# A change to a kernel

A Trainium2 kernel in raw Bass. Each change is traced through the code before it is run; then its result is given, and at the end why.

## The inputs

From the reference program:

~~~python
kernel_name = 'mk_flamingo_gated_d4_seqx_r8_9c19eb'
~~~

The reference program's inputs, by name, type and shape:

~~~text
x: float32 [8, 128, 128]
ctx_1024: float32 [8, 77, 128]
fside_Bx16xSxS2_0: float32 [8, 16, 128, 77]
fside_SxS2_0: float32 [128, 77]
mask_BxS2_bf0: bool [8, 77]
mask_BxS2_bk1: bool [8, 77]
g_xattn: float32 [4]
g_ffn: float32 [4]
L0_xattn_Wq: float32 [128, 128]
L0_xattn_bq: float32 [128]
L0_xattn_Wk: float32 [128, 128]
L0_xattn_bk: float32 [128]
L0_xattn_Wv: float32 [128, 128]
L0_xattn_bv: float32 [128]
L0_xattn_Wo: float32 [128, 128]
L0_xattn_bo: float32 [128]
L0_ffn_router_w: float32 [128, 7]
L0_ffn_routing_bias: float32 [7]
L0_ffn_shared_gate: float32 [128, 352]
L0_ffn_shared_up: float32 [128, 352]
L0_ffn_shared_down: float32 [352, 128]
L0_ffn_routed_gate: float32 [7, 128, 352]
L0_ffn_routed_up: float32 [7, 128, 352]
L0_ffn_routed_down: float32 [7, 352, 128]
L1_xattn_Wq: float32 [128, 128]
L1_xattn_bq: float32 [128]
L1_xattn_Wk: float32 [128, 128]
L1_xattn_bk: float32 [128]
L1_xattn_Wv: float32 [128, 128]
L1_xattn_bv: float32 [128]
L1_xattn_Wo: float32 [128, 128]
L1_xattn_bo: float32 [128]
L1_ffn_router_w: float32 [128, 8]
L1_ffn_up_w: float32 [7, 128, 512]
L1_ffn_gate_w: float32 [7, 128, 512]
L1_ffn_down_w: float32 [7, 512, 128]
L1_ffn_shared_up_w: float32 [128, 512]
L1_ffn_shared_gate_w: float32 [128, 512]
L1_ffn_shared_down_w: float32 [512, 128]
L2_xattn_ln_gamma: float32 [128]
L2_xattn_ln_beta: float32 [128]
L2_xattn_w_q: float32 [128, 1024]
L2_xattn_w_kv: float32 [128, 2048]
L2_xattn_w_out: float32 [1024, 128]
L2_xattn_b_out: float32 [128]
L2_xattn_gate: float32 [1]
L2_ffn_router_w: float32 [8, 128]
L2_ffn_gate_w: float32 [8, 128, 256]
L2_ffn_gate_b: float32 [8, 256]
L2_ffn_up_w: float32 [8, 128, 256]
L2_ffn_up_b: float32 [8, 256]
L2_ffn_down_w: float32 [8, 256, 128]
L2_ffn_down_b: float32 [8, 128]
L3_xattn_Wq: float32 [128, 512]
L3_xattn_Wkv: float32 [128, 1024]
L3_xattn_Wo: float32 [512, 128]
L3_xattn_ln_x_g: float32 [128]
L3_xattn_ln_x_b: float32 [128]
L3_xattn_ln_l_g: float32 [128]
L3_xattn_ln_l_b: float32 [128]
L3_xattn_ln_o_g: float32 [128]
L3_xattn_ln_o_b: float32 [128]
L3_ffn_W_router: float32 [128, 8]
L3_ffn_b_router: float32 [8]
L3_ffn_W1: float32 [8, 128, 512]
L3_ffn_b1: float32 [8, 512]
L3_ffn_W2: float32 [8, 512, 128]
L3_ffn_b2: float32 [8, 128]
~~~

## The kernel

This version passes the check below. Parts that the changes do not touch are left out, as marked.

~~~python
from contextlib import ExitStack
import concourse.bass as bass
from concourse import mybir
F32 = mybir.dt.float32
BF16 = mybir.dt.bfloat16
F32R = mybir.dt.float32r
U8 = mybir.dt.uint8
ACT = mybir.ActivationFunctionType
ALU = mybir.AluOpType
AX = mybir.AxisListType
B, S, D, SK = 8, 128, 128, 77
SP = SK + 1
T = B * S
HALF = T // 2
E = 8
# ... lines 16 to 24 left out
(BQ0, BK0, BV0, BO0, BQ1, BK1, BV1, BO1, G2, B2, BO2, XG3, XB3, LG3, LB3, OG3, OB3) = range(17)
# ... lines 26 to 31 left out
GX, GF, GATE2, RB0, RB3 = 0, 4, 8, 9, 17
NROW = 25
# ... lines 34 to 51 left out
def build(nc, a, out):
    ctx = ExitStack()
    with ctx:
        def sb(name, shape, dt=F32):
            return ctx.enter_context(nc.sbuf_tensor(name, shape, dt))
# ... lines 57 to 59 left out
        xn = sb("xn", [D, T])
# ... lines 61 to 66 left out
        tg = sb("tg", [128, NROW])
# ... lines 68 to 75 left out
        rw = sb("rw", [D, 4, E])
# ... lines 77 to 89 left out
        sel = sb("sel", [128, E, 128], BF16)
        identb = sb("identb", [128, 128], BF16)
        with ExitStack() as sparse:
# ... lines 93 to 116 left out
            qb = sb_sparse("qb", [128, T], BF16)
            zq = sb_sparse("zq", [128, T], BF16)
            sd = sb_sparse("sd", [128, T])
# ... lines 120 to 124 left out
            fs = sb_sparse("fs", [96, 4, 64])
            f0 = sb_sparse("f0", [32, 4, 64])
# ... lines 127 to 132 stand in the diff
            q1 = sb_dense("q1", [128, T])
            p1 = sb_dense("p1", [128, 2, 16, SP])
            pt1 = sb_dense("pt1", [SK, 4, 512])
            neg1 = sb_dense("neg1", [128, 2, 16], F32R)
            sum1 = sb_dense("sum1", [128, 2, 2, 16])
            bh, bl = (sb_dense(k, [128, B, SP], F32R) for k in ("bh", "bl"))
            o41 = sb_dense("o41", [128, 512])
            wo41 = sb_dense("wo41", [128, 4, 128])
        with ExitStack() as wide:
# ... lines 142 to 144 left out
            qw = sb_wide("qw", [128, 8, T])
# ... lines 146 to 151 left out
            kw3 = kw[:].rearrange("p (c b s) -> p c b s", c=4, s=KEYS[3])
            vw2 = vw[0:SK, :].rearrange("p (b n) -> p b n", b=B)
# ... lines 154 to 161 stand in the diff
        hb = sb("hb", [128, 4, HALF])
        rt = sb("rt", [128, 12, B, E])
        rc = sb("rc", [128, 6, B])
        ps = ctx.enter_context(nc.psum_tensor("ps", [128, 8, 512], F32))
# ... lines 166 to 179 left out
        xh_s, xl_s = sem("xh_s"), sem("xl_s")
        wh_s = sem("wh_s")
        wl_s, wd_s = sem("wl_s"), sem("wd_s")
        hh_s, hl_s = sem("hh_s"), sem("hl_s")
        wf_s = sem("wf_s")
        x_rdy = sem("x_rdy")
        c_ps, sq_s, var_ps, ln_s, rs_s, xn_s, aff_s = (sem(n) for n in ("c_ps", "sq_s", "var_ps", "ln_s", "rs_s", "xn_s", "aff_s"))
        un_ps, ua_s, uv_s = sem("un_ps"), sem("ua_s"), sem("uv_s")
        s_ps, tm_s, lw_s, e_s, sw_s, rc_s, p_s = (sem(n) for n in ("s_ps", "tm_s", "lw_s", "e_s", "sw_s", "rc_s", "p_s"))
        pt_ps, pt_s, vf_ps, va_s, vv_s, pv_ps, ot_s, out_ps, y_s = (sem(n) for n in (
# ... lines 190 to 210 left out
        f1_ps, mx_s, m1_ps, e1_s, su_s, sum_s, pn_s = (sem(n) for n in ("f1_ps", "mx_s", "m1_ps", "e1_s", "su_s", "sum_s", "pn_s"))
# ... lines 212 to 219 left out
        LN = []
# ... lines 221 to 224 left out
        def context():
            for i in range(2):
                LN.append((cxf[:, i * CXH:(i + 1) * CXH], cxnf[:, i * CXH:(i + 1) * CXH], CXH, XG3, XB3))
        def ln_pair(src, dst, g=None, b=None):
            at = len(LN)
            for i in range(2):
                LN.append((src[:, i * HALF:(i + 1) * HALF], dst[:, i * HALF:(i + 1) * HALF], HALF, g, b))
            return at
        LN_A, LN_F, LN_Y, TWICE = [], [], None, set()
        for l in range(4):
            LN_A.append(ln_pair(x, xn, *{2: (G2, B2), 3: (LG3, LB3)}.get(l, ())))
            if l >= 2:
# ... lines 237 to 246 stand in the diff
            if LN[u][3] is None:
                eng.wait_ge(xn_s, u + 1)
            else:
                eng.wait_ge(aff_s, AFF[u + 1])
# ... lines 251 to 279 left out
        def _(sp):
# ... lines 281 to 301 left out
            for h in range(2):
                sp.wait_ge(x_rdy, 15 + h)
                sp.dma_start(out[:, h * HALF:(h + 1) * HALF], x[:, h * HALF:(h + 1) * HALF]).then_inc(out_s, 16)
            sp.wait_ge(out_s, 32)
        @block.tensor
        def _(pe):
            def layernorm_centers(u0, ready=lambda i: None):
                for u in (u0, u0 + 1):
                    src, _, n, _, _ = LN[u]
                    ready(u - u0)
                    pe.matmul(ps[:, ln_banks(u)[0], 0:n], center, src, start=True, stop=True).then_inc(c_ps, 1)
            def center_unit(u):
                src, _, n, _, _ = LN[u]
                pe.matmul(ps[:, ln_banks(u)[0], 0:n], center, src, start=True, stop=True).then_inc(c_ps, 1)
            def spread_unit(u):
                n = LN[u][2]
                pe.wait_ge(sq_s, u + 1)
                pe.matmul(ps[:, ln_banks(u)[1], 0:n], mean, sq[:, u % 2, 0:n], start=True, stop=True).then_inc(var_ps, 1)
            def layernorm_spreads(u0):
                for u in (u0, u0 + 1):
                    n = LN[u][2]
                    pe.wait_ge(sq_s, u + 1)
                    pe.matmul(ps[:, ln_banks(u)[1], 0:n], mean, sq[:, u % 2, 0:n], start=True, stop=True).then_inc(var_ps, 1)
# ... lines 325 to 330 stand in the diff
                elif r == 1:
# ... lines 332 to 370 left out
            def scores(l, b):
# ... lines 372 to 375 left out
                pe.wait_ge(lw_s, n)
# ... lines 377 to 416 left out
            def weigh(l, b):
# ... lines 418 to 421 left out
                for h in range(HEADS[l]):
                    a, c = h % 2, h // 2
                    if l == 2:
                        if h % 4 == 0:
                            pe.wait_ge(pt_s, 4 * n + h // 4 + 1)
                        if h == 0:
                            pe.wait_ge(y_s, 2 * B + 1 + n)
# ... lines 429 to 454 left out
            def attention_wide(l):
                pe.wait_ge(ld_wa[l], 16)
                context_unit(l, 0)
                layernorm_centers(LN_A[l], lambda i: pe.wait_ge(x_rdy, 4 * l - 1 + i))
# ... lines 459 to 471 left out
                for b in range(B):
# ... lines 473 to 476 left out
                    if b:
# ... lines 478 to 488 stand in the diff
                pe.wait_ge(ld_wa[0], 16)
# ... lines 490 to 503 left out
            def sparse_queries():
                for h in range(2):
                    ln_done(pe, LN_A[0] + h)
                    pe.wait_ge(kall_s, h + 1)
                    pe.matmul(ps[:, 6 + h, :], wa[0][:, 0:128], xn[:, h * HALF:h * HALF + HALF], start=True, stop=True).then_inc(qall_ps, 1)
# ... lines 509 to 515 left out
            def spreads_of_scores():
# ... lines 517 to 522 left out
                for h in range(2):
                    pe.wait_ge(zq_s, h + 1)
                    pe.matmul(ps[:, 6 + h, :], same[:], zq[:, h * HALF:h * HALF + HALF], start=True, stop=True).then_inc(r2_ps, 1)
# ... lines 526 to 675 left out
            def dense_queries():
                for h in range(2):
                    ln_done(pe, LN_A[1] + h)
                    pe.wait_ge(k1_s, h + 1)
                    pe.matmul(ps[:, 6 + h, :], wa[1][:, 0:128], xn[:, h * HALF:h * HALF + HALF], start=True, stop=True).then_inc(q1_ps, 1)
            def dense_scores(b, h):
# ... lines 682 to 684 left out
                if b:
                    pe.wait_ge(e1_s, 2 * b - 1 + h)
# ... lines 687 to 720 left out
            def dense_project(b):
                pe.wait_ge(o41_s, b + 1)
                pe.wait_ge(wo1_s, 1)
                pe.wait_ge(y_s, 1 + B + b)
# ... lines 725 to 727 left out
            def attention_dense():
# ... lines 729 to 734 left out
                for b in range(1, B + 1):
                    if b < B:
                        dense_scores(b, 0)
                    dense_turn(b - 1, 0)
                    dense_turn(b - 1, 1)
# ... lines 740 to 752 stand in the diff
                    pe.wait_ge(ld_wa[0], 16)
                    attention_sparse()
# ... lines 755 to 757 left out
                    return
                attention_wide(l)
# ... lines 760 to 766 stand in the diff
                def spread(j, b):
                    pe.wait_ge(cbs_s, 4 * j + (2 * E * l + b + 1))
                    j, b = (j + b // 4, b % 4) if isinstance(j, int) else (j, b)
                    e = 2 * j + b // 2
                    w = sel[:, e, :] if isinstance(e, int) else sel[:, bass.ds(e, 1), :].rearrange("p a n -> p (a n)")
                    pe.matmul(ps[:, 6 + b % 2, :], w, cT3[:, b % 2 * HALF:b % 2 * HALF + HALF], start=True, stop=True).then_inc(cb_ps, 1)
                def gate_up(j, k):
                    p, h, c = place(k)
                    if k % (2 * n) == 0:
                        pe.wait_ge(wl_s, 2 * j + (E * l + k // (2 * n) + 1))
                    if k == n and isinstance(j, int) and j == 0:
                        pe.wait_ge(xl_s, 2 * l + 2)
                    pe.wait_ge(h_s, j * NU + (U0[l] + k + 1))
                    hs = slice(h * HALF, h * HALF + HALF)
                    for q in range(2 if GATED[l] else 1):
                        ws = slice(q * up + c * 128, q * up + c * 128 + 128)
                        o = ps[:, 2 * q + k % 2, :]
                        pe.matmul(o, Wh[p][:, ws], xh[:, hs], start=True, stop=False)
                        pe.matmul(o, Wh[p][:, ws], xl[:, hs], start=False, stop=False)
                        m = pe.matmul(o, Wl[p][:, ws], xh[:, hs], start=False, stop=True)
                    m.then_inc(gu_ps, 1)
# ... lines 788 to 805 left out
                def step(j, i, last=False):
# ... lines 807 to 809 left out
                    if k < NU or not last:
                        gate_up(j, k)
                    if i < NU or not last:
# ... lines 813 to 825 stand in the diff
                c3b = ps[:, 5, :].bitcast(BF16)
                for t in range(B):
                    m = pe.transpose(c3b[0:32, t * 128:t * 128 + 128], c3[:, t, :], identb[:])
# ... lines 829 to 840 left out
            for l in range(4):
# ... lines 842 to 845 left out
                elif l == 1:
# ... lines 847 to 856 stand in the diff
            def layernorm_squares(u0):
                for u in (u0, u0 + 1):
                    n = LN[u][2]
                    act.wait_ge(c_ps, u + 1)
                    act.activation(sq[:, u % 2, 0:n], ps[:, ln_banks(u)[0], 0:n], ACT.Square).then_inc(sq_s, 1)
            def layernorm(u0):
                layernorm_squares(u0)
                layernorm_rest(u0)
            def square_unit(u):
                n = LN[u][2]
                act.wait_ge(c_ps, u + 1)
                act.activation(sq[:, u % 2, 0:n], ps[:, ln_banks(u)[0], 0:n], ACT.Square).then_inc(sq_s, 1)
            def root_unit(u):
                n = LN[u][2]
                act.wait_ge(var_ps, u + 1)
                scale, bias = (1.0 + EPS, eps2) if u in TWICE else (1.0, eps)
                act.activation(lnv[:, u % 2, 0:n], ps[:, ln_banks(u)[1], 0:n], ACT.Ln, scale=scale, bias=bias[:, 0:1]).then_inc(ln_s, 1)
                act.wait_ge(ln_s, u + 1)
                act.activation(rstd[:, u % 2, 0:n], lnv[:, u % 2, 0:n], ACT.Exp, scale=-0.5).then_inc(rs_s, 1)
# ... lines 876 to 878 left out
            def context_unit(l, r):
# ... lines 880 to 892 left out
                act.activation(dst, src, ACT.Copy).then_inc(ua_s, 1)
            def token_unit(l, h, k):
                act.wait_ge(un_ps, UNIT0[l] + SHADOW[l] + 4 * h + k + 1)
                if l == 3 and k < 2:
                    dst = kw3[:, 2 * k:2 * k + 2, 4 * h:4 * h + 4, SK:SK + S]
                    act.activation(dst, ps[:, 6:8, :].rearrange("p i (b s) -> p i b s", s=S), ACT.Copy).then_inc(ua_s, 1)
                else:
                    c = 2 * k if l == 2 else 2 * (k - 2)
                    act.activation(qw[:, c:c + 2, h * HALF:h * HALF + HALF], ps[:, 6:8, :], ACT.Copy, scale=QSCALE[l]).then_inc(ua_s, 1)
            def gap_unit(l):
                act.wait_ge(un_ps, UNIT0[l] + GAP[l] + 1)
                if l == 2:
                    act.activation(vw2[:, 2, :], ps[0:SK, 6:8, :], ACT.Copy).then_inc(ua_s, 1)
                else:
                    act.activation(vl3[:, 0:2, :], ps[:, 6:8, :], ACT.Copy).then_inc(ua_s, 1)
            def late_values(l, b):
                act.wait_ge(vf_ps, LATE0[l] + LATE[l] * b + 1)
                if l == 2:
                    act.activation(vw2[:, b + AHEAD[l], 0:512], ps[0:SK, 7, :], ACT.Copy).then_inc(va_s, 1)
                else:
                    act.activation(vl3[:, b + AHEAD[l], :], ps[:, 6, :], ACT.Copy).then_inc(va_s, 1)
            def exps(l, b):
                n, W_ = B * (l - 2) + b, HEADS[l] * KEYS[l]
                act.wait_ge(lw_s, n + 1)
                act.activation(pw[:, b % 3, 0:W_], pw[:, b % 3, 0:W_], ACT.Exp).then_inc(e_s, 1)
            def turned(l, b, k):
                n, rows = B * (l - 2) + b, (S if l == 3 and k % 2 else SK)
                act.wait_ge(pt_ps, 4 * n + k + 1)
                act.wait_ge(pv_ps, parts_of(l, b))
                act.activation(pt[0:rows, k * 512:k * 512 + 512], ps[0:rows, 4 + k % 2, :], ACT.Copy).then_inc(pt_s, 1)
            def projected(l, b):
                act.wait_ge(out_ps, B * (l - 2) + b + 1)
                if l < 3:
# ... lines 926 to 931 stand in the diff
                layernorm_rest(LN_A[l])
# ... lines 933 to 941 left out
                for b in range(B):
                    turned(l, b, 0)
                    turned(l, b, 1)
                    if b:
# ... lines 946 to 957 stand in the diff
                for h in range(2):
# ... lines 959 to 961 left out
            def sparse_guess(h):
                act.wait_ge(r2_s, h + 1)
                half = sd[:, h * HALF:h * HALF + HALF]
                act.activation(half, half, ACT.Ln, scale=8 ** -0.5 / SK, bias=tiny[:, 0:1]).then_inc(gl_s, 1)
                act.wait_ge(gl_s, h + 1)
                act.activation(half, half, ACT.Exp, scale=0.5).then_inc(ge_s, 1)
                act.wait_ge(ge_s, h + 1)
                act.activation(half, half, ACT.Identity, bias=shift[:, 0:1]).then_inc(gd_s, 1)
            def sparse_queries():
                act.wait_ge(kt_ps, 1)
                act.activation(kt[:, 0:4, :], ps[0:SK, 2, :], ACT.Copy).then_inc(kta_s, 1)
                for h in range(2):
                    act.wait_ge(qall_ps, h + 1)
                    act.activation(qall[:, h * HALF:h * HALF + HALF], ps[:, 6 + h, :], ACT.Identity, bias=v1(BQ0)).then_inc(qall_s, 1)
                    act.activation(qb[:, h * HALF:h * HALF + HALF], ps[:, 6 + h, :], ACT.Identity, bias=v1(BQ0)).then_inc(qb_s, 1)
                sparse_guess(0)
                for h in range(2):
                    act.wait_ge(vall_ps, h + 1)
                    act.activation(vall[:, 4 * h:4 * h + 4, :], ps[0:SK, 4 + h, :], ACT.Copy).then_inc(vall_s, 1)
# ... lines 981 to 1007 left out
            def sparse_projected(b):
                act.wait_ge(op_ps, b + 1)
                act.activation(y[:, b * S:b * S + S], ps[:, 7, 0:128], ACT.Identity, bias=v1(BO0)).then_inc(y_s, 1)
# ... lines 1011 to 1047 left out
            def dense_inputs():
# ... lines 1049 to 1053 left out
                act.activation(bh[:], bias1[:], ACT.Copy).then_inc(bh_s, 1)
            def dense_queries():
                for h in range(2):
                    act.wait_ge(q1_ps, h + 1)
                    act.activation(q1[:, h * HALF:h * HALF + HALF], ps[:, 6 + h, :], ACT.Identity, bias=v1(BQ1)).then_inc(q1_s, 1)
            def dense_exp(b, h):
# ... lines 1060 to 1062 left out
                act.activation(p1[:, b % 2, 8 * h:8 * h + 8, :].rearrange("p (u h) s -> p u (h s)", u=2), ps[:, 2 * h:2 * h + 2, 0:4 * SP],
                               ACT.Exp).then_inc(e1_s, 1)
            def dense_turned(b, g):
# ... lines 1066 to 1068 left out
                act.activation(pt1[:, g, :], ps[0:SK, 4, :], ACT.Copy).then_inc(ta1_s, 1)
# ... lines 1070 to 1074 left out
            def dense_projected(b):
                act.wait_ge(op1_ps, b + 1)
                act.activation(y[:, b * S:b * S + S], ps[:, 7, 0:128], ACT.Identity, bias=v1(BO1)).then_inc(y_s, 1)
            def attention_dense():
# ... lines 1079 to 1081 left out
                for b in range(1, B + 1):
                    if b >= 2:
                        dense_weighed(b - 2)
# ... lines 1085 to 1096 stand in the diff
                    attention_sparse()
                    return
                if l == 1:
                    attention_dense()
                    return
# ... lines 1102 to 1111 stand in the diff
                    act.preload_act_table(ACT.Silu)
                NU = 4 * n
# ... lines 1114 to 1136 left out
                def high(j, i):
# ... lines 1138 to 1142 left out
                    act.activation(hh[:, i % 4, :], hb[:, i % 4, :], ACT.Copy).then_inc(hh_s, 1)
                def shares(j, b):
                    act.wait_ge(cb_ps, 4 * j + (2 * E * l + b + 1))
                    act.wait_ge(t_sum, 4 * j + (2 * E * l + b + 1))
                    act.activation(cbs[:, b % 2, :], ps[:, 6 + b % 2, :], ACT.Copy).then_inc(cbs_s, 1)
# ... lines 1148 to 1163 left out
            act.activation(tg[:], row[:], ACT.Tanh).then_inc(tanh_s, 1)
            act.wait_ge(init_v, 8)
            for l in range(4):
# ... lines 1167 to 1171 left out
                elif l == 1:
                    layernorm_squares(LN_A[1])
# ... lines 1174 to 1183 stand in the diff
            g.sem_inc(dn_ps, 4)
            g.sem_inc(h_s, 2)
# ... lines 1186 to 1189 left out
            g.sem_inc(y_s, 1)
            def wide_shares(l, b):
# ... lines 1192 to 1194 left out
                g.tensor_tensor(P, P, col[:, b % 3, 2, 0:h].unsqueeze(2).to_broadcast([128, h, nk]), ALU.mult).then_inc(p_s, 1)
# ... lines 1196 to 1211 left out
            def sparse_guess(b):
# ... lines 1213 to 1216 left out
                g.tensor_tensor(gm[:, b % 4, :, :], sd[:, b * S:b * S + S].unsqueeze(1).to_broadcast([128, 4, 128]),
                                pick1.unsqueeze(2).to_broadcast([128, 4, 128]), ALU.mult).then_inc(gm_s, 1)
            def tables():
                g.wait_ge(ld_t, 16 * len(TABLES))
                g.memset(bias1[:, :, SK:SP], NEG)
                g.tensor_scalar(bias1[:, :, 0:SK], pad[:], NEG, None, ALU.mult).then_inc(tab_s, 1)
                g.wait_ge(tab_s, 1)
                g.tensor_tensor(bias1[:, :, 0:SK], bias1[:, :, 0:SK], fside[:].unsqueeze(1).to_broadcast([128, B, SK]), ALU.add).then_inc(tab_s, 1)
                g.tensor_scalar(mrow[:], keep[0:1], -1.0, MASKED, ALU.add, ALU.mult).then_inc(tab_s, 1)
            def sparse_queries(b):
# ... lines 1227 to 1230 left out
                g.tensor_tensor(qm[:, b % 4, :, :], qall[:, b * S:b * S + S].unsqueeze(1).to_broadcast([128, 4, 128]),
                                picks.unsqueeze(2).to_broadcast([128, 4, 128]), ALU.mult).then_inc(qm_s, 1)
            def dense_keys():
                for b in range(B):
# ... lines 1235 to 1237 left out
                    g.tensor_tensor(km1[:, b, :, 0:SK], k1[:, b, :].unsqueeze(1).to_broadcast([128, 4, SK]),
                                    picks.unsqueeze(2).to_broadcast([128, 4, SK]), ALU.mult).then_inc(km1_s, 1)
                    if b == 0:
                        g.wait_ge(ld_wa[1], 16)
                        g.tensor_tensor(wo41[:], wa[1][:, 384:512].unsqueeze(1).to_broadcast([128, 4, 128]),
                                        pick1.unsqueeze(2).to_broadcast([128, 4, 128]), ALU.mult).then_inc(wo1_s, 1)
            def dense_shares(b, h):
# ... lines 1245 to 1247 left out
                g.tensor_tensor(P, P, sum1[:, b % 2, 1, heads].unsqueeze(2).to_broadcast([128, 8, SP]), ALU.mult).then_inc(pn_s, 1)
            def split_weights(l, p, j):
# ... lines 1250 to 1252 left out
                for k, (c0, c1, done) in enumerate(((0, up, wl_s), (up, up + n * 128, wd_s))):
# ... lines 1254 to 1267 left out
                    g.tensor_tensor(l_, w_, h_.bitcast(F32), ALU.subtract).then_inc(done, 1)
                    if not isinstance(j, int):
                        gather(l, j * 4 + (2 * p + k - 4), k)
            def gather(l, b, h):
                g.wait_ge(t_sum, b + (2 * E * l + 3))
# ... lines 1273 to 1279 stand in the diff
                    for p in range(2):
                        split_weights(l, p, j)
# ... lines 1282 to 1288 left out
            g.tensor_tensor(wo4[:], wa[0][:, 384:512].unsqueeze(1).to_broadcast([128, 4, 128]),
                            pick1.unsqueeze(2).to_broadcast([128, 4, 128]), ALU.mult).then_inc(wo4_s, 1)
# ... lines 1291 to 1315 left out
        def _(v):
# ... lines 1317 to 1337 left out
            def ln_unit(u):
                _, dst, n, g, b = LN[u]
                v.wait_ge(rs_s, u + 1)
                v.tensor_tensor(dst, ps[:, ln_banks(u)[0], 0:n], rstd[:, u % 2, 0:n], ALU.mult).then_inc(xn_s, 1)
# ... lines 1342 to 1347 stand in the diff
            def context_unit(l, r):
# ... lines 1349 to 1362 left out
            def token_unit(l, h, k):
                v.wait_ge(un_ps, UNIT0[l] + SHADOW[l] + 4 * h + k + 1)
                if l == 3 and k < 2:
                    dst = kw3[:, 2 * k:2 * k + 2, 4 * h:4 * h + 4, SK:SK + S]
                    v.tensor_copy(dst, ps[:, 4:6, :].rearrange("p i (b s) -> p i b s", s=S)).then_inc(uv_s, 1)
                else:
                    c = 2 * k if l == 2 else 2 * (k - 2)
                    v.tensor_scalar(qw[:, c:c + 2, h * HALF:h * HALF + HALF], ps[:, 4:6, :], QSCALE[l], None, ALU.mult).then_inc(uv_s, 1)
            def wide_lower(l, b):
# ... lines 1372 to 1381 left out
                v.tensor_tensor(P4, S4, top.unsqueeze(3).to_broadcast(view), ALU.subtract).then_inc(lw_s, 1)
            def wide_sums(l, b):
# ... lines 1384 to 1387 left out
                v.tensor_reduce(col[:, b % 3, 1, 0:h], pw[:, b % 3, 0:h * nk].rearrange("p (h s) -> p h s", s=nk), AX.X, ALU.add).then_inc(sw_s, 1)
# ... lines 1389 to 1399 left out
            def attention_wide(l):
                context_unit(l, 1)
                layernorm(LN_A[l])
# ... lines 1403 to 1411 left out
                for b in range(B):
                    if b + 1 < B:
                        wide_sums(l, b + 1)
                    if b + 2 < B:
# ... lines 1416 to 1422 stand in the diff
                v.wait_ge(kv_s, 1)
                v.tensor_scalar(ksum[:], ksum[:], -1.0 / SK, None, ALU.mult).then_inc(kv_s, 1)
                v.wait_ge(kv_s, 2)
                v.tensor_tensor(kc[:], kall[:], ksum[:].unsqueeze(2).to_broadcast([128, B, SK]), ALU.add).then_inc(kc_s, 1)
            def same_heads():
                v.tensor_scalar(same[:].rearrange("p (h d) -> p h d", d=8), hmask.unsqueeze(2).to_broadcast([128, 16, 8]), 0.0, None, ALU.is_gt)
            def sparse_guess():
                v.wait_ge(kt_ps, 2)
                v.tensor_copy(kt[:, 4:8, :], ps[0:SK, 3, :]).then_inc(ktv_s, 1)
                for h in range(2):
                    v.wait_ge(cc_ps, h + 1)
                    v.tensor_tensor(cm[:, 4 * h:4 * h + 4, :].rearrange("p b (h d) -> p b h d", d=8), ps[:, h, :].rearrange("p (b h d) -> p b h d", b=4, d=8),
                                    hmask.unsqueeze(1).unsqueeze(3).to_broadcast([128, 4, 16, 8]), ALU.mult).then_inc(cm_s, 1)
                for h in range(2):
                    hs = slice(h * HALF, h * HALF + HALF)
                    v.wait_ge(cq_ps, h + 1)
                    v.wait_ge(qall_s, h + 1)
                    v.tensor_tensor(zq[:, hs], ps[:, 2 + h, :], qall[:, hs], ALU.mult).then_inc(zq_s, 1)
                    v.wait_ge(r2_ps, h + 1)
                    v.tensor_scalar(sd[:, hs], ps[:, 6 + h, :], 0.0, None, ALU.max).then_inc(r2_s, 1)
# ... lines 1443 to 1458 left out
            def step_down(b, u, e):
                v.wait_ge(sum_ps[u], EVALS * b + e + 1)
                v.wait_ge(rcp_s[u], EVALS * b + e + 1)
                v.scalar_tensor_tensor(out=dlt[:, u, :], in0=rcp[:, u, :], scalar=MOST[e], in1=ps[:, 4 + u, 0:256], op0=ALU.min, op1=ALU.mult).then_inc(dlt_s[u], 1)
# ... lines 1463 to 1543 left out
            def dense_inputs():
# ... lines 1545 to 1548 left out
                v.tensor_tensor(bl[:], bias1[:], bh[:].bitcast(F32), ALU.subtract).then_inc(bl_s, 1)
# ... lines 1550 to 1556 left out
            def dense_sums(b, h):
                v.wait_ge(e1_s, 2 * b + h + 1)
# ... lines 1559 to 1561 left out
                v.tensor_reduce(sum1[:, b % 2, 0, heads], p1[:, b % 2, heads, :], AX.X, ALU.add).then_inc(su_s, 1)
# ... lines 1563 to 1569 left out
            def attention_dense():
# ... lines 1571 to 1574 left out
                for b in range(1, B + 1):
# ... lines 1576 to 1579 left out
                        dense_top(b, 1)
                    dense_turned(b - 1, 3)
# ... lines 1582 to 1587 stand in the diff
                    return
                if l == 1:
# ... lines 1590 to 1592 left out
            def route(l, between):
# ... lines 1594 to 1604 left out
                def first(values, m, oh):
                    step(v.tensor_tensor(oh, values, spread(m), ALU.is_equal))
                    step(v.tensor_tensor(oh, oh, rv, ALU.mult))
# ... lines 1608 to 1614 stand in the diff
                    if l == 0:
# ... lines 1616 to 1618 left out
                        step(v.tensor_scalar(w1, X, 1.0, None, ALU.add))
# ... lines 1620 to 1622 left out
                else:
                    step(v.tensor_copy(val, logits))
                top(val, m1)
                if l:
                    step(v.tensor_tensor(L, val, spread(m1), ALU.subtract))
# ... lines 1628 to 1656 left out
                step(v.tensor_reduce(s1, w1, AX.X, ALU.add))
                if l == 2:
                    step(v.tensor_scalar(s1, s1, 1e-9, None, ALU.add))
# ... lines 1660 to 1662 left out
                step(v.tensor_tensor(res[:, :, 0:n], w1, spread(r1), ALU.mult))
                parts(l, step)
            def parts(l, step):
                c, r1, r2 = rt[:, 9], rt[:, 10], rt[:, 11]
                step(v.tensor_scalar(c, c, tg[:, GF + l:GF + l + 1], None, ALU.mult))
                step(v.tensor_copy(c3[:, :, 0:E], c))
                step(v.tensor_tensor(r1, c, c3[:, :, 0:E], ALU.subtract))
                step(v.tensor_copy(c3[:, :, E:2 * E], r1))
                step(v.tensor_tensor(r2, r1, c3[:, :, E:2 * E], ALU.subtract))
                step(v.tensor_copy(c3[:, :, 2 * E:3 * E], r2))
                v.sem_inc(c3_s, 1)
                step.end()
# ... lines 1675 to 1684 stand in the diff
                    if i >= NU:
                        j, i = j + 1, i - NU
# ... lines 1687 to 1691 left out
                    if l == 2:
# ... lines 1693 to 1696 left out
                        v.scalar_tensor_tensor(out=hb[:, i % 4, :], in0=up, scalar=ub, in1=gs[:, i % 2, :],
                                               op0=ALU.add, op1=ALU.mult).then_inc(h_s, 1)
                    else:
                        v.tensor_tensor(hb[:, i % 4, :], up, gs[:, i % 2, :], ALU.mult).then_inc(h_s, 1)
                def low(j, i):
# ... lines 1702 to 1713 left out
                    v.tensor_tensor(hl[:, i % 4, :], hb[:, i % 4, :], hh[:, i % 4, :].bitcast(F32), ALU.subtract).then_inc(hl_s, 1)
                def combine(j, b):
# ... lines 1716 to 1719 left out
                    if l < 2:
                        v.tensor_tensor(tt[:, h, :], ps[:, 4 + h, :], cbs[:, h, :], ALU.mult).then_inc(t_sum, 1)
                    else:
# ... lines 1723 to 1726 left out
                        v.scalar_tensor_tensor(out=tt[:, h, :], in0=ps[:, 4 + h, :], scalar=db, in1=cbs[:, h, :],
                                               op0=ALU.add, op1=ALU.mult).then_inc(t_sum, 1)
                def update(h):
                    v.wait_ge(t_sum, 2 * E * l + 2 * E + h + 1)
                    v.wait_ge(pa_s, 2 * (E - 1) * (l + 1) + h + 1)
                    xs = x[:, h * HALF:h * HALF + HALF]
                    v.tensor_tensor(xs, xs, tt[:, h, :], ALU.add).then_inc(x_rdy, 1)
                def step(j, i, last=False):
# ... lines 1735 to 1739 left out
                    if i >= 2 and (i - n - 1) % n == 0 and b >= 0:
                        combine(j, b)
                        if last and b >= 2:
# ... lines 1743 to 1753 stand in the diff
                v.tensor_copy(cT3[0:32, :], ps[0:32, 5, :].bitcast(BF16)).then_inc(ct_s, 1)
                with v.Fori(0, E // 2 - 1) as j:
                    for i in range(2, NU + 2):
# ... lines 1757 to 1770 stand in the diff
            v.memset(eps[:], EPS).then_inc(init_v, 1)
            v.memset(eps2[:], EPS ** 2).then_inc(init_v, 1)
# ... lines 1773 to 1780 left out
            v.tensor_tensor(tg[:, GX + 2:GX + 3], tg[:, GX + 2:GX + 3], tg[:, GATE2:GATE2 + 1], ALU.mult).then_inc(tg_s, 1)
            v.wait_ge(tg_s, 1)
            for l in range(4):
# ... lines 1784 to 1786 left out
                    dense_inputs()
                if l < 2:
# ... lines 1789 to 1799 stand in the diff
    import concourse.bacc as bacc
    from concourse.bass_utils import run_bass_kernel_spmd as run
# ... lines 1802 to 1808 left out
    const[:, CENTER:CENTER + 128] = np.eye(128) - 1.0 / D
    const[:, MEAN:MEAN + 128] = 1.0 / D
# ... lines 1811 to 1817 left out
    sel = np.zeros((128, E, 128), ml_dtypes.bfloat16)
    for e in range(E):
        sel[[e, E + e, 2 * E + e], e] = 1
    identb = np.eye(128).astype(ml_dtypes.bfloat16)
# ... lines 1822 to 1828 left out
    rw = np.stack([np.concatenate([i["L0_ffn_router_w"], np.zeros((D, 1), f)], 1), i["L1_ffn_router_w"], i["L2_ffn_router_w"].T,
# ... lines 1830 to 1871 left out
~~~

## The check

Each version is built for the chip and then run in the instruction-level simulator with its race detector on. The run must end, and the outputs must be finite and agree with the reference within bounds. A version can fail by a data race, a semaphore race, a deadlock, NaN or inf, wrong values, a read of memory that it has not written, or a refusal by the build. The simulator fills memory that was never written with NaN and refuses most reads of bytes that still belong to an earlier tile. The race detector takes semaphore waits and drains, with what follows from them, as order. Queue order serves between TensorE's matmuls and transposes, except in the row-tile case below; on another engine it does not order a compute instruction's write after an earlier compute instruction's read, whatever the distance. It also counts as data races, when nothing orders them, two engines on one PSUM bank and 32-partition quadrant, reads included; two matmuls from different row tiles of one tiling mode into one bank and quadrant; and two Pool instructions in which different Q7 cores both read or both write the same 16 partitions, the cores being counted from each operand's start partition. A wait on an engine's compute instruction covers its earlier compute instructions. Most reads of SBUF or PSUM bytes last written under another tensor's name are refused, padding included.

## Change 1, to the kernel above

~~~diff
--- before.py
+++ after.py
@@ -127,6 +127,7 @@
         with ExitStack() as dense:
             def sb_dense(name, shape, dt=F32):
                 return dense.enter_context(nc.sbuf_tensor(name, shape, dt))
+            sb_dense("apart", [128, 4 * 1536 + 2 * T])
             k1 = sb_dense("k1", [128, B, SK])
             km1 = sb_dense("km1", [128, B, 4, SP])
             v1b = sb_dense("v1b", [SK, B, 128])
@@ -154,8 +155,8 @@
             vc3 = vw[0:SK, 0:4096].rearrange("p (b n) -> p b n", b=B)
             vl3 = vw[:, 4096:8192].rearrange("p (b n) -> p b n", b=B)
         Wh, Wl = ([sb(f"{k}{p}", [128, 1536], F32R) for p in range(2)] for k in ("Wh", "Wl"))
+        xh, xl = (sb(k, [D, T], F32R) for k in ("xh", "xl"))
         hh, hl = (sb(k, [128, 4, HALF], F32R) for k in ("hh", "hl"))
-        xh, xl = (sb(k, [D, T], F32R) for k in ("xh", "xl"))
         gs = sb("gs", [128, 2, HALF])
         cbs = sb("cbs", [128, 2, HALF])
         tt = sb("tt", [128, 2, HALF])
@@ -237,10 +238,17 @@
                 TWICE |= {LN_A[l], LN_A[l] + 1}
             if l == 0:
                 context()
-            if l == 3:
-                LN_Y = ln_pair(y, y, OG3, OB3)
-            LN_F.append(ln_pair(x, xn))
+            if l < 3:
+                LN_F.append(ln_pair(x, xn))
+        LN_Y = len(LN)
+        LN_F.append(LN_Y + 1)
+        for h in range(2):
+            half = slice(h * HALF, h * HALF + HALF)
+            LN.append((y[:, half], y[:, half], HALF, OG3, OB3))
+            LN.append((x[:, half], xn[:, half], HALF, None, None))
         AFF = [sum(1 for u in LN[:i] if u[3] is not None) for i in range(len(LN) + 1)]
+        def f_unit(l, h):
+            return LN_F[l] + (2 * h if l == 3 else h)
         def ln_banks(u):
             return (u % 2, 2 + u % 2)
         def ln_done(eng, u):
@@ -325,6 +333,9 @@
             def layernorm(u0, ready=lambda i: None):
                 layernorm_centers(u0, ready)
                 layernorm_spreads(u0)
+            def stay_warm(n):
+                for i in range(n):
+                    pe.matmul(ps[:, 4, 0:256], identb[:], sel[:, 0:2, :].rearrange("p a n -> p (a n)"), start=True, stop=True)
             def unit_free(l, r):
                 if r == 0:
                     pe.wait_ge(cbs_s, 2 * E * l + 2)
@@ -478,11 +489,27 @@
                         project(l, b - 1)
                     if l == 2 and late(l, b):
                         late_values(l, b, 0)
+                    if b == B - 2:
+                        pe.wait_ge(lw_s, B * (l - 1))
+                        if l == 3:
+                            pe.wait_ge(y_s, B * 3 + B // 2 + 1)
+                            center_unit(LN_Y)
+                        else:
+                            pe.wait_ge(x_rdy, 4 * l + 1)
+                            center_unit(f_unit(l, 0))
+                    if b == B - 1 and l == 3:
+                        pe.wait_ge(x_rdy, 4 * l + 1)
+                        center_unit(f_unit(l, 0))
                     turn(l, b, 2)
                     turn(l, b, 3)
+                    if b == B - 2:
+                        spread_unit(LN_Y if l == 3 else f_unit(l, 0))
+                    if b == B - 1 and l == 3:
+                        spread_unit(f_unit(l, 0))
                     if late(l, b):
                         late_values(l, b, LATE[l] - 1)
                     weigh(l, b)
+                stay_warm(7)
                 project(l, B - 1)
             def sparse_inputs():
                 pe.wait_ge(ld_cx, 16)
@@ -740,13 +767,20 @@
                     if b < B:
                         dense_scores(b, 1)
                         dense_lower(b, 0)
+                    else:
+                        pe.wait_ge(e1_s, 2 * B)
+                        pe.wait_ge(x_rdy, 5)
+                        center_unit(f_unit(1, 0))
                     dense_turn(b - 1, 2)
                     dense_turn(b - 1, 3)
                     if b < B:
                         dense_lower(b, 1)
+                    else:
+                        spread_unit(f_unit(1, 0))
                     if b >= 2:
                         dense_project(b - 2)
                     dense_values(b - 1)
+                stay_warm(6)
                 dense_project(B - 1)
             def attention(l):
                 if l == 0:
@@ -760,7 +794,7 @@
             def experts(l):
                 n, H = NC[l], NC[l] * 128
                 up, down = H, (2 * H if GATED[l] else H)
-                ln_done(pe, LN_F[l])
+                ln_done(pe, f_unit(l, 0))
                 NU = 4 * n
                 def place(i):
                     return i // (2 * n) % 2, i // n % 2, i % n
@@ -813,13 +847,31 @@
                         down_(j, i)
                 if l == 0:
                     pe.wait_ge(ld_t, 16 * len(TABLES))
-                for t in range(B):
-                    if t == B // 2:
-                        ln_done(pe, LN_F[l] + 1)
-                    m = pe.matmul(ps[:, 7, t * E:t * E + E], xn[:, t * S:t * S + S], rw[:, l, :], start=True, stop=True)
+                def logits(t):
+                    return pe.matmul(ps[:, 6 if l == 1 else 7, t * E:t * E + E], xn[:, t * S:t * S + S], rw[:, l, :], start=True, stop=True)
+                for t in range(B // 2):
+                    logits(t)
+                if l == 3:
+                    pe.wait_ge(y_s, B * 4 + 1)
+                    center_unit(LN_Y + 2)
+                    stay_warm(4)
+                    spread_unit(LN_Y + 2)
+                    stay_warm(18)
+                if l:
+                    pe.wait_ge(x_rdy, 4 * l + 2)
+                    center_unit(f_unit(l, 1))
+                    stay_warm(4)
+                    spread_unit(f_unit(l, 1))
+                    pe.wait_ge(xl_s, 2 * l + 1)
+                    gate_up(0, 0)
+                    stay_warm(4)
+                ln_done(pe, f_unit(l, 1))
+                for t in range(B // 2, B):
+                    m = logits(t)
                 m.then_inc(lg_ps, 1)
-                pe.wait_ge(xl_s, 2 * l + 1)
-                for k in range(3):
+                if l == 0:
+                    pe.wait_ge(xl_s, 1)
+                for k in range(1 if l else 0, 3):
                     gate_up(0, k)
                 step(0, 0)
                 pe.wait_ge(c3_s, l + 1)
@@ -847,10 +899,6 @@
                     dense_inputs()
                     layernorm_spreads(LN_A[1])
                 attention(l)
-                if l == 3:
-                    layernorm(LN_Y, lambda i: pe.wait_ge(y_s, B * 3 + (i + 1) * B // 2 + 1))
-                if l:
-                    layernorm(LN_F[l], lambda i: pe.wait_ge(x_rdy, 4 * l + 1 + i))
                 experts(l)
         @block.scalar
         def _(act):
@@ -926,6 +974,10 @@
                     act.activation(y[:, b * S:b * S + S], ps[:, 6, 0:128], ACT.Identity, bias=v1(BO2)).then_inc(y_s, 1)
                 else:
                     act.activation(y[:, b * S:b * S + S], ps[:, 6, 0:128], ACT.Copy).then_inc(y_s, 1)
+            def high_x(l, h):
+                hs = slice(h * HALF, h * HALF + HALF)
+                ln_done(act, f_unit(l, h))
+                act.activation(xh[:, hs], xn[:, hs], ACT.Copy).then_inc(xh_s, 1)
             def attention_wide(l):
                 layernorm_squares(LN_A[l])
                 context_unit(l, 0)
@@ -946,12 +998,22 @@
                         projected(l, b - 1)
                     if l == 2 and late(l, b):
                         late_values(l, b)
+                    unit = None
+                    if b == B - 2:
+                        unit = LN_Y if l == 3 else f_unit(l, 0)
+                    if b == B - 1 and l == 3:
+                        unit = f_unit(l, 0)
+                    if unit is not None:
+                        square_unit(unit)
                     turned(l, b, 2)
                     turned(l, b, 3)
+                    if unit is not None:
+                        root_unit(unit)
                     if l == 3 and late(l, b):
                         late_values(l, b)
                     if b + 2 < B:
                         exps(l, b + 2)
+                high_x(l, 0)
                 projected(l, B - 1)
             def sparse_inputs():
                 act.wait_ge(ld_vec, 16)
@@ -1085,12 +1147,17 @@
                     dense_turned(b - 1, 0)
                     if b < B:
                         dense_exp(b, 0)
+                    else:
+                        square_unit(f_unit(1, 0))
                     dense_turned(b - 1, 2)
                     if b < B:
                         dense_exp(b, 1)
+                    else:
+                        root_unit(f_unit(1, 0))
                     if b >= 2:
                         dense_projected(b - 2)
                 dense_weighed(B - 1)
+                high_x(1, 0)
                 dense_projected(B - 1)
             def attention(l):
                 if l == 0:
@@ -1102,10 +1169,8 @@
                 attention_wide(l)
             def experts(l):
                 n = NC[l]
-                for h in range(2):
-                    hs = slice(h * HALF, h * HALF + HALF)
-                    ln_done(act, LN_F[l] + h)
-                    act.activation(xh[:, hs], xn[:, hs], ACT.Copy).then_inc(xh_s, 1)
+                for h in range(1 if l else 0, 2):
+                    high_x(l, h)
                 act.wait_ge(rx_in, l + 1)
                 act.activation(rt[:, 1], rt[:, 0], ACT.Exp, scale=-1.0 if l == 0 else 1.0).then_inc(rx_s, 1)
                 if l < 3:
@@ -1174,10 +1239,9 @@
                     dense_inputs()
                     layernorm_rest(LN_A[1])
                 attention(l)
-                if l == 3:
-                    layernorm(LN_Y)
-                if l:
-                    layernorm(LN_F[l])
+                for u in {0: (), 3: (LN_Y + 2, f_unit(3, 1))}.get(l, (f_unit(l, 1),)):
+                    square_unit(u)
+                    root_unit(u)
                 experts(l)
         @block.gpsimd
         def _(g):
@@ -1273,7 +1337,7 @@
                 xs = x[:, h * HALF:h * HALF + HALF]
                 g.tensor_tensor(xs, xs, tt[:, h, :], ALU.add).then_inc(pa_s, 1)
             def split_layer(l):
-                g.wait_ge(y_s, B * (l + 1) + 1)
+                g.wait_ge(y_s, B * l + 2 if l else B + 1)
                 for p in range(2):
                     split_weights(l, p, 0)
                 with g.Fori(1, E // 2) as j:
@@ -1342,6 +1406,18 @@
                 if g is not None:
                     v.wait_ge(xn_s, u + 1)
                     v.tensor_scalar(dst, dst, v1(g), v1(b), ALU.mult, ALU.add).then_inc(aff_s, 1)
+            def residual(l, h):
+                if l < 3:
+                    v.wait_ge(y_s, B * l + (h + 1) * B // 2 + 1)
+                else:
+                    ln_done(v, LN_Y + 2 * h)
+                xs, ys = x[:, h * HALF:h * HALF + HALF], y[:, h * HALF:h * HALF + HALF]
+                v.scalar_tensor_tensor(out=xs, in0=ys, scalar=tg[:, GX + l:GX + l + 1], in1=xs,
+                                       op0=ALU.mult, op1=ALU.add).then_inc(x_rdy, 1)
+            def low_x(l, h):
+                hs = slice(h * HALF, h * HALF + HALF)
+                v.wait_ge(xh_s, 2 * l + h + 1)
+                v.tensor_tensor(xl[:, hs], xn[:, hs], xh[:, hs].bitcast(F32), ALU.subtract).then_inc(xl_s, 1)
             def layernorm(u0):
                 ln_unit(u0)
                 ln_unit(u0 + 1)
@@ -1416,7 +1492,15 @@
                         wide_lower(l, b + 2)
                     if l == 2 and late(l, b):
                         late_values(l, b)
+                    if b == B - 1:
+                        ln_unit(f_unit(l, 0))
                     weighed(l, b)
+                    if b == B - 3 and l == 2:
+                        residual(l, 0)
+                    if b == B - 2 and l == 3:
+                        ln_unit(LN_Y)
+                        residual(l, 0)
+                low_x(l, 0)
             def keys_centered():
                 v.wait_ge(kall_s, 2)
                 v.tensor_reduce(ksum[:], kall[:], AX.X, ALU.add).then_inc(kv_s, 1)
@@ -1582,6 +1666,10 @@
                     if b < B:
                         dense_sums(b, 0)
                         dense_sums(b, 1)
+                    if b == B - 1:
+                        residual(1, 0)
+                ln_unit(f_unit(1, 0))
+                low_x(1, 0)
             def attention(l):
                 if l == 0:
                     attention_sparse()
@@ -1608,7 +1696,7 @@
                     step(v.reduce_max(s2, oh, AX.X))
                     step(v.tensor_tensor(oh, rv, spread(s2), ALU.is_equal))
                 v.wait_ge(lg_ps, l + 1)
-                logits = ps[:, 7, 0:B * E].rearrange("p (t e) -> p t e", e=E)
+                logits = ps[:, 6 if l == 1 else 7, 0:B * E].rearrange("p (t e) -> p t e", e=E)
                 if l in (0, 3):
                     rb = row[:, (RB0 if l == 0 else RB3):][:, 0:E].unsqueeze(1).to_broadcast([128, B, E])
                     step(v.tensor_tensor(rt[:, 0], logits, rb, ALU.add))
@@ -1675,10 +1763,6 @@
             def experts(l):
                 n = NC[l]
                 NU = 4 * n
-                def low_x(h):
-                    hs = slice(h * HALF, h * HALF + HALF)
-                    v.wait_ge(xh_s, 2 * l + h + 1)
-                    v.tensor_tensor(xl[:, hs], xn[:, hs], xh[:, hs].bitcast(F32), ALU.subtract).then_inc(xl_s, 1)
                 def hidden(j, i):
                     if not GATED[l]:
                         return
@@ -1743,11 +1827,12 @@
                             update(b - 2)
                 def between(k):
                     if k == 0:
-                        low_x(1)
+                        low_x(l, 1)
                         hidden(0, 0)
                     else:
                         step(0, 0)
-                low_x(0)
+                if l == 0:
+                    low_x(0, 0)
                 route(l, between)
                 step(0, 1)
                 v.wait_ge(ct_ps, l + 1)
@@ -1757,14 +1842,6 @@
                         step(j, i)
                 for i in range(2, NU + 2):
                     step(E // 2 - 1, i, True)
-            def residual(l, h):
-                if l < 3:
-                    v.wait_ge(y_s, B * l + (h + 1) * B // 2 + 1)
-                else:
-                    ln_done(v, LN_Y + h)
-                xs, ys = x[:, h * HALF:h * HALF + HALF], y[:, h * HALF:h * HALF + HALF]
-                v.scalar_tensor_tensor(out=xs, in0=ys, scalar=tg[:, GX + l:GX + l + 1], in1=xs,
-                                       op0=ALU.mult, op1=ALU.add).then_inc(x_rdy, 1)
             v.memset(c3[:], 0.0).then_inc(init_v, 1)
             v.memset(cT3[:], 0.0).then_inc(init_v, 1)
             v.memset(onerow[:], 1.0).then_inc(init_v, 1)
@@ -1789,11 +1866,10 @@
                     layernorm(LN_A[l])
                 attention(l)
                 if l:
-                    for h in range(2):
-                        if l == 3:
-                            ln_unit(LN_Y + h)
-                        residual(l, h)
-                    layernorm(LN_F[l])
+                    if l == 3:
+                        ln_unit(LN_Y + 2)
+                    residual(l, 1)
+                    ln_unit(f_unit(l, 1))
                 experts(l)
 def kernel(**inputs):
     import numpy as np
~~~

### Trace

1. Hunks in diff order.
   - Dense stack: `apart`, (6144+2048)*4 = 32768 bytes, ahead of k1.
   - `xh, xl` move ahead of `hh, hl`.
   - LN list: layer 3 interleaves y and x halves; adds `f_unit`.
   - PE: adds `stay_warm` (bank 4, identb, sel). Center/spread units go inside the last wide and dense iterations, split logits (bank 6 at l=1) and an early `gate_up(0, 0)` into experts.
   - ACT: adds `high_x`; square/root units inside attention.
   - Pool: `split_layer` waits y_s B*l+2.
   - DVE: residual, low_x, ln_unit move earlier.

2. LN numbering. Appends give A0 0,1; context 2,3; F0 4,5; A1 6,7; F1 8,9; A2 10,11; F2 12,13; A3 14,15; then y0 16, x0 17, y1 18, x1 19. `LN_F.append(LN_Y + 1)` makes f_unit(3,0)=17 and f_unit(3,1)=19. PE centers run 16, 17, 18, 19, and ACT and DVE use the same order, so c_ps, sq_s, var_ps, rs_s and xn_s stay in step.

3. Counts. The out waits on x_rdy 15+h agree with four increments per layer, so residual half h brings 4l+1+h. Dense waits 5, wide 4l+1, and the second half 4l+2: these match. y_s starts at 1; layer 3's first half is 24+4+1 = `B * 3 + B // 2 + 1`, all of it 33 = `B * 4 + 1`. Both fit.

4. Does wide attention deadlock at the tail? At l=2, PE b=6 has issued project(5). DVE runs residual(2,0) after weighed(5), needing y_s 21, which ACT gives with projected(3) at b=4. PE then centers 12; ACT squares, does turned 2 and 3, then roots; PE spreads after turn 3. DVE's ln_unit(12) at b=7 needs rs_s 13. No cycle.
   At l=3, b=6 handles 16; DVE does ln_unit(16) and residual after weighed(6); PE b=7 centers 17 on x_rdy 13; ACT squares after projected(6); DVE's ln_unit(17) precedes weighed(7), but PE's spread also precedes weigh(7). The printed order advances.

5. Banks 0 to 3 in that tail: `pe.wait_ge(lw_s, B * (l - 1))` requires all eight lowerings of the layer. These are DVE instructions, and DVE's earlier reads are covered. Unit 16 uses banks 0 and 2, and unit 17 uses 1 and 3. Unit 18 reuses 0, whose reader ln_unit(16) precedes x_rdy 13. Unit 19 waits x_rdy 14, after ln_unit(17). No pair is left unordered.

6. Dense tail. `pe.wait_ge(e1_s, 2 * B)` releases all score banks before unit 8 (banks 0, 2). DVE's residual(1,0) at b=7 needs y_s 13; dense_projected(3) comes at b=5. On the last trip PE does turns 0 and 1, center 8, turns 2 and 3, spread 8; ACT does turned 0, square, turned 2, root. ln_unit(8), high_x and low_x follow, and PE's dense_project(7) depends on none of them. This closes.

7. stay_warm. Are its operands written? PE waited `ld_t` for all TABLES in experts(0), before any call; the table list itself is left out. Both operands are bf16, and the output is 256 fp32 columns in one bank. In bank 4 the last turned copy must precede the weigh or values matmul that reads its result; weigh shows `pe.wait_ge(pt_s, ...)` for l=2, while the other branch and the weigh output banks are left out. In experts, downs use bank 4 later on the same queue.

8. Early gate_up(0,0) writes bank 0 and, gated, bank 2. At l=1,2 the last reader of 0 was ln_unit(8 or 12), covered by `ln_done(pe, f_unit(l, 0))`; bank 2's reader, the Ln, precedes it. At l=3 these were unit 18's, ahead of x_rdy 14. Banks 1 and 3 are reused after `ln_done(pe, f_unit(l, 1))`. It waits xl_s 2l+1 from low_x(l,0), which now runs before route, and wl_s from Pool, whose split is freed by y_s. The logits held back behind it are not needed by either visible producer.

9. Split logits: each matmul has start=True and never accumulates, so bit clearing loses no sum. At l=1 bank 7 may still be read by ACT's dense_projected(7), hence bank 6; DVE's `logits` uses the same index. At l=2,3 projected(7) reads bank 6 while logits use 7. The spread into 6 and 7 comes after c3_s, thus after route's reads.

10. SBUF aliases, dense: Wh/Wl take 24576 bytes and xh/xl 8192, together exactly `apart`. Pool's split and high_x/low_x during dense attention therefore hit no dense tensor. k1 onward now overlaps hh, hl, gs, cbs, tt, hb, rt and rc. Writes of k1/v1b derive from PE matmuls queued after layer 0's downs; PE's prior reads of hh/hl are then complete. p1 (53408 to 63392 from the base) overlaps tt, but dense exps follow x_rdy through q1, and update waits pa_s. bh overlaps rt rows 9 to 11; ACT reaches it after shares, which follow c3_s. In layer 1 route writes rt over pt1 after lg_ps, behind every PE read.

11. SBUF aliases, wide: what lies under Wh..xl? qw is 8*1024*4 = 32768 bytes, the same size, but line 144 before it is left out. If qw is at the base, its readers are the scores. ACT's high_x and DVE's low_x follow lw_s of all eight. Pool's split follows wide_shares(l,7) if queued first, as is likely; that caller is left out. The y_s wait alone would not cover it. hh/hl change place too, but their old PE reads precede any context unit on the same queue, and un_ps orders the copies. Offsets from gs on are unchanged. The printed lines show no collision.

12. xn and x writes. ln_unit(f0) overwrites xn half 0 at b=7. Token queries precede the scores; any late value from xn needs batch b+AHEAD, and gap_unit already fills the first two, so half 0 is consumed early, with vf_ps through ACT ordering it. In-place y half 0 is disjoint from projections 4 to 7.

13. sq, lnv and rstd reuse by parity: 18 after 16 is ordered through x_rdy 13 and c_ps; 19 after 17 through high_x's ln_done. Layer 0 keeps high_x for both halves and low_x(0,0).

14. Weighing: no fault is established. The riskiest access is the early Wh/xh/xl writing during attention, closed for dense by `sb_dense("apart", ...)` and for wide by lw_s and Pool order, with line 144 unseen. The forecast is a pass.

Verdict before the run: it passes the check (chance of passing: 77 in 100).

### Result

The version passed the check. It also gave the right result on a Trainium2 chip.

## Why change 1 passed

A near version failed with a data race:

~~~text
RaceCondition: Single-core race (core 0)
WRITE(Wl0) without proper synchronization with prior op READ(qm) which is PE instruction #642, but this WRITE is only synchronized with PE instructions through #633.
Prior Instruction I-1092 :  PE Matmult wait:S[rv_s0]>=20 out=[dt.float32@ps_set:[[4096, 77], [1, 512]]] in=[dt.float32@qm_set+512:[[2048, 32], [1, 512]], dt.float32@kc_set+385:[[616, 32], [1, 77]]] start_tensor_calc=True stop_tensor_calc=False tile_size=(32, 128) tile_position=(0, 0) 
[cut]
~~~

From that version to this one:

~~~diff
--- before.py
+++ after.py
@@ -128,4 +128,5 @@
             def sb_dense(name, shape, dt=F32):
                 return dense.enter_context(nc.sbuf_tensor(name, shape, dt))
+            sb_dense("apart", [128, 4 * 1536 + 2 * T])
             k1 = sb_dense("k1", [128, B, SK])
             km1 = sb_dense("km1", [128, B, 4, SP])
@@ -155,6 +156,6 @@
             vl3 = vw[:, 4096:8192].rearrange("p (b n) -> p b n", b=B)
         Wh, Wl = ([sb(f"{k}{p}", [128, 1536], F32R) for p in range(2)] for k in ("Wh", "Wl"))
+        xh, xl = (sb(k, [D, T], F32R) for k in ("xh", "xl"))
         hh, hl = (sb(k, [128, 4, HALF], F32R) for k in ("hh", "hl"))
-        xh, xl = (sb(k, [D, T], F32R) for k in ("xh", "xl"))
         gs = sb("gs", [128, 2, HALF])
         cbs = sb("cbs", [128, 2, HALF])
@@ -848,5 +849,5 @@
                     pe.wait_ge(ld_t, 16 * len(TABLES))
                 def logits(t):
-                    return pe.matmul(ps[:, 7, t * E:t * E + E], xn[:, t * S:t * S + S], rw[:, l, :], start=True, stop=True)
+                    return pe.matmul(ps[:, 6 if l == 1 else 7, t * E:t * E + E], xn[:, t * S:t * S + S], rw[:, l, :], start=True, stop=True)
                 for t in range(B // 2):
                     logits(t)
@@ -1337,5 +1338,5 @@
                 g.tensor_tensor(xs, xs, tt[:, h, :], ALU.add).then_inc(pa_s, 1)
             def split_layer(l):
-                g.wait_ge(y_s, B * l + 2)
+                g.wait_ge(y_s, B * l + 2 if l else B + 1)
                 for p in range(2):
                     split_weights(l, p, 0)
@@ -1696,5 +1697,5 @@
                     step(v.tensor_tensor(oh, rv, spread(s2), ALU.is_equal))
                 v.wait_ge(lg_ps, l + 1)
-                logits = ps[:, 7, 0:B * E].rearrange("p (t e) -> p t e", e=E)
+                logits = ps[:, 6 if l == 1 else 7, 0:B * E].rearrange("p (t e) -> p t e", e=E)
                 if l in (0, 3):
                     rb = row[:, (RB0 if l == 0 else RB3):][:, 0:E].unsqueeze(1).to_broadcast([128, B, E])
~~~

The easiest place to break is Pool's early weight split. Before the change, `split_layer` waited for `B * (l + 1) + 1`, all of a layer's projections. The near version waited for `B * l + 2`, which at l=0 is 2. Since y_s begins at 1 (`g.sem_inc(y_s, 1)`), the first sparse projection meets that.

Its message pairs Pool's likely write of Wl0 with PE #642 reading qm, while the wait covers PE only through #633. The read pairs qm with kc, so it is layer 0's sparse attention. Wl0 takes bytes that the sparse tensors give back, and later batches still read qm.

This version waits `B * l + 2 if l else B + 1`: 9 at l=0, the old value, reached only after all eight sparse projections. For l=1 the early value 10 stays, and `sb_dense("apart", ...)` (32768 bytes) covers Wh, Wl, xh and xl (24576 + 8192), so no dense tensor lies there.

The message names neither the dense overlap nor the logits' move to bank 6 at l=1; leaving out either alone is not run. The deciding rule is the check's: accesses by two engines to the same bytes, one of them a write, need an order made by waits or drains. The pass shows it was met here.

The trace in hindsight. Step 10 closed the dense overlap and step 9 the bank 6 move. The sparse overlap at l=0, where the near version raced, was never examined.

Step 1 is false: "`split_layer` waits y_s B*l+2" omits `if l else B + 1`; at l=0 the wait is 9, not 2.

Step 12 is false for l=2: "gap_unit already fills the first two"; there it writes `vw2[:, 2, :]`, index 2 alone. Only l=3 writes `0:2`.

Steps 7 and 11 rested on left-out lines: bank 4's other users, the place of qw, and the caller of wide_shares. The pass settles those doubts for the simulated run. The chip result was right, which does not prove each order.

To carry over. When a wait that guards writes into reused SBUF is lowered by a formula over layers, evaluate it for each layer, the first included, and check which earlier tensors' reads the new count still covers.
